# A change to a kernel

A Trainium2 kernel in Tile. Each change is traced through the code before it is run; then its result is given, and at the end why.

## The inputs

The reference program's inputs, by name, type and shape:

~~~text
x: float32 [4096, 256]
adj: int32 [4096, 4096]
L0_gnn_W1: float32 [8, 256, 32]
L0_gnn_a1: float32 [8, 64]
L0_gnn_W2: float32 [8, 256, 32]
L0_gnn_a2: float32 [8, 64]
L1_gnn_w_qkv: float32 [256, 768]
L1_gnn_w_proj: float32 [256, 256]
L1_gnn_b_proj: float32 [256]
L1_gnn_w1: float32 [256, 1024]
L1_gnn_b1: float32 [1024]
L1_gnn_w2: float32 [1024, 256]
L1_gnn_b2: float32 [256]
L1_gnn_g1: float32 [256]
L1_gnn_be1: float32 [256]
L1_gnn_g2: float32 [256]
L1_gnn_be2: float32 [256]
~~~

## The kernel

This version passes the check below. Parts that the changes do not touch are left out, as marked.

~~~python
from contextlib import ExitStack
import concourse.bass as bass
import concourse.tile as tile
from concourse import mybir
from concourse.masks import make_identity
from concourse._compat import with_exitstack
F32 = mybir.dt.float32
BF = mybir.dt.bfloat16
F16 = mybir.dt.float16
F8 = mybir.dt.float8e4
# ... lines 11 to 16 stand in the diff
PSUM = bass.MemoryType.PSUM
DRAM = bass.MemoryType.DRAM
P = 128
BIG = 2.0**100
# ... lines 21 to 23 left out
def general_layers(
    ctx: ExitStack,
    tc: tile.TileContext,
    x: bass.AP,
    adj: bass.AP,
# ... lines 29 to 44 left out
):
    nc = tc.nc
    N, D = x.shape
    H, _, O = gat_w1.shape
    F = w1.shape[1]
    NT = N // P
    DC = D // P
    FC = F // P
    NB = 512
    NNB = N // NB
    TB = NB // P
    MC = 8
    NMC = NT // MC
    HC = P // O
# ... lines 59 to 61 left out
    const = ctx.enter_context(tc.tile_pool(name="const", bufs=1))
# ... lines 63 to 69 left out
    ident = const.tile([P, P], BF, name="ident")
# ... lines 71 to 73 left out
    KR = 2 * H + 1
# ... lines 75 to 86 left out
    with tc.tile_pool(name="ps_x", bufs=4, space=PSUM) as ps_x:
        for q in range(NT // 4):
# ... lines 89 to 92 left out
            for c in range(DC):
                pt = ps_x.tile([P, NB], F32, name="pt")
# ... lines 95 to 104 left out
    def to_rows(dst, cols, k, ps_pool):
        for q in range(NT // 8):
            pr = ps_pool.tile([KR, 8, P], BF, name="pr", tag="turn")
# ... lines 108 to 128 left out
    def row_peaks(peak, t, v, score, ps_pool, pool):
        part = pool.tile([P, H, NNB], F32, name="part")
        for w in range(NNB):
            cols = slice(w * NB, (w + 1) * NB)
            for hp in range(H // 2):
                ps = ps_pool.tile([P, 2, NB], F32, name="ps_peak")
# ... lines 135 to 140 left out
    def shift_rows(peak, tops, ps_pool, pool):
        cols = pool.tile([P, NT, KR], BF, name="shift_cols")
# ... lines 143 to 170 left out
    def gat_layer(src_t, dst_t, w, a, first):
        with ExitStack() as layer:
            prep = layer.enter_context(tc.tile_pool(name="prep", bufs=1))
            w_ext = prep.tile([P, DC, D + 2 * H], F32, name="w_ext")
# ... lines 175 to 199 left out
            with ExitStack() as scope:
                rows = scope.enter_context(tc.tile_pool(name="rows", bufs=3))
                work = scope.enter_context(tc.tile_pool(name="peak_work", bufs=2))
                once = scope.enter_context(tc.tile_pool(name="peak_once", bufs=1))
                ps_t = scope.enter_context(tc.tile_pool(name="ps_t", bufs=2, space=PSUM))
# ... lines 205 to 229 left out
                stage = None
                for t in range(NT):
                    v = load_rows(rows, t, first)
                    if first:
                        if t % 2 == 0:
                            stage = work.tile([P, NT, 2 * P], BF, name="stage")
                        for q in range(NT // 8):
                            pt = ps_t.tile([P, 8, P], BF, name="pv", tag="turn")
                            for m in range(8):
                                mt = 8 * q + m
# ... lines 240 to 243 left out
                        if t % 2 == 1:
                            at = t // 2 % 2 * 2 * P
# ... lines 246 to 255 left out
            vals = layer.enter_context(tc.tile_pool(name="vals", bufs=1))
            biases = layer.enter_context(tc.tile_pool(name="biases", bufs=5))
            work = layer.enter_context(tc.tile_pool(name="gat_work", bufs=2))
            tail = layer.enter_context(tc.tile_pool(name="gat_tail", bufs=1))
            ps_s = layer.enter_context(tc.tile_pool(name="ps_s", bufs=2, space=PSUM))
            ps_a = layer.enter_context(tc.tile_pool(name="ps_a", bufs=2, space=PSUM))
            ps_m = layer.enter_context(tc.tile_pool(name="ps_m", bufs=2, space=PSUM))
            v_sb = new_values(vals, "v_sb")
            for t in range(NT):
                pv = ps_m.tile([P, NB], F32, name="misc")
# ... lines 266 to 315 left out
                            ps = ps_s.tile([P, 2, NB], F32, name="ps")
# ... lines 317 to 383 left out
    wts = ctx.enter_context(tc.tile_pool(name="wts", bufs=1))
    vals = ctx.enter_context(tc.tile_pool(name="t_vals", bufs=1))
    ln = ctx.enter_context(tc.tile_pool(name="ln", bufs=1))
# ... lines 387 to 391 left out
    g1_sb = by_feature(g1, DC, "g1_sb")
    be1_sb = by_feature(be1, DC, "be1_sb")
# ... lines 394 to 399 left out
    wp_sb = wts.tile([P, DC, D], F32, name="wp_sb")
# ... lines 401 to 438 left out
    with tc.tile_pool(name="qkv_w", bufs=1) as qkv_w, tc.tile_pool(
        name="ps_q", bufs=4, space=PSUM
    ) as ps_q:
        wq_sb = qkv_w.tile([P, DC, 3 * D], F32, name="wq_sb")
        nc.sync.dma_start(wq_sb, w_qkv.rearrange("(c p) e -> p c e", p=P))
        for nb in range(NNB):
            cols = slice(nb * NB, (nb + 1) * NB)
# ... lines 446 to 462 left out
            for t in range(TB):
                pv = ps_q.tile([P, NB], F32, name="misc")
# ... lines 465 to 475 left out
    with ExitStack() as scope:
        rows = scope.enter_context(tc.tile_pool(name="t_rows", bufs=3))
        work = scope.enter_context(tc.tile_pool(name="t_peak_work", bufs=2))
        once = scope.enter_context(tc.tile_pool(name="t_peak_once", bufs=1))
        ps_p = scope.enter_context(tc.tile_pool(name="t_ps_p", bufs=3, space=PSUM))
        ps_t = scope.enter_context(tc.tile_pool(name="t_ps_t", bufs=2, space=PSUM))
# ... lines 482 to 498 left out
    work = ctx.enter_context(tc.tile_pool(name="t_work", bufs=2))
    tail = ctx.enter_context(tc.tile_pool(name="t_tail", bufs=1))
    ps_s = ctx.enter_context(tc.tile_pool(name="t_ps_s", bufs=2, space=PSUM))
    ps_a = ctx.enter_context(tc.tile_pool(name="t_ps_a", bufs=2, space=PSUM))
    ps_m = ctx.enter_context(tc.tile_pool(name="t_ps_m", bufs=2, space=PSUM))
    for nb in range(NNB):
        cols = slice(nb * NB, (nb + 1) * NB)
# ... lines 506 to 509 left out
        for c in range(DC):
            den = ln.tile([P, NB], F32, name="t_den", tag="dev")
            for hp in range(c * HC // 2, (c + 1) * HC // 2):
                av = ps_a.tile([P, NB], F32, name="av")
                for mt in range(NT):
                    ps = ps_s.tile([P, 2, NB], F32, name="ps")
# ... lines 516 to 560 left out
        HB = NB // 2
        for u in range(2):
# ... lines 563 to 576 left out
            for t in range(HB // P):
                at = u * HB + t * P
# ... lines 579 to 604 left out
class Checks:
    def __init__(self, nc, pool, n):
        self.nc = nc
        self.ok = pool.tile([P, n], F32, name="checks")
        nc.vector.memset(self.ok, 1.0)
        self.n = 0
    def column(self, rows=P):
        self.n += 1
        return self.ok[:rows, self.n - 1 : self.n]
    def below(self, pool, values, bound):
        top = pool.tile([P, 1], F32, name="check_top", tag="check_top")
        self.nc.vector.tensor_reduce(
            top, values, AX.X, ALU.max, apply_absolute_value=True
        )
        self.nc.vector.tensor_scalar(self.column(), top, bound, None, op0=ALU.is_le)
    def above(self, pool, values, bound):
        low = pool.tile([values.shape[0], 1], F32, name="check_low", tag="check_low")
        self.nc.vector.tensor_reduce(low, values, AX.X, ALU.min)
        self.nc.vector.tensor_scalar(
            self.column(values.shape[0]), low, bound, None, op0=ALU.is_ge
# ... lines 625 to 631 stand in the diff
    def __init__(self, nc, blocks, tiles):
        self.nc, self.blocks, self.tiles = nc, blocks, tiles
    def load(self, to, at, cols=slice(None)):
        end = at + to.shape[1]
        for block, start, n in zip(self.blocks, block_starts(self.tiles), self.tiles):
            a, b = max(at, start), min(end, start + n)
            if a < b:
                self.nc.sync.dma_start(
                    to[:, a - at : b - at, :],
                    block[(a - start) * P : (b - start) * P, cols].rearrange(
# ... lines 642 to 645 left out
def graph_attention(
# ... lines 647 to 650 left out
    mask_d,
    weights,
    checks: Checks,
):
    nc = tc.nc
    N = adj.shape[0]
    H, D, O = weights[0][0].shape
    DC = D // P
    NT = N // P
    NL = len(weights)
    STARTS = [block_starts(tiles) for tiles in TILES]
    BT = max(max(tiles) for tiles in TILES)
# ... lines 663 to 670 stand in the diff
    BW = 6 * VW
    dram = ctx.enter_context(tc.tile_pool(name="g_dram", bufs=1, space=DRAM))
    s_d = [dram.tile([H, N], F32, name=f"s_d{l}") for l in range(NL)]
    keep = ctx.enter_context(tc.tile_pool(name="g_keep", bufs=1))
    some = ctx.enter_context(tc.tile_pool(name="g_some", bufs=2))
    mask_p = ctx.enter_context(tc.tile_pool(name="g_mask", bufs=11))
    stage_p = ctx.enter_context(tc.tile_pool(name="g_stage", bufs=2))
    rows_p = ctx.enter_context(tc.tile_pool(name="g_rows", bufs=3))
    t_p = ctx.enter_context(tc.tile_pool(name="g_t", bufs=3))
    s_p = ctx.enter_context(tc.tile_pool(name="g_s", bufs=2))
    ep = ctx.enter_context(tc.tile_pool(name="g_ep", bufs=1))
    ps = ctx.enter_context(tc.tile_pool(name="g_ps", bufs=1, space=PSUM))
    ident = keep.tile([P, P], BF, name="g_ident")
# ... lines 684 to 692 stand in the diff
    once = keep.tile([P, P], F8, name="g_once")
    nc.scalar.activation(once, ident, AF.Identity, saturate=False)
# ... lines 695 to 746 stand in the diff
            nc.sync.dma_start(
                L.w_ext[:, c, 0:D].rearrange("p (h o) -> p h o", o=O),
                w[:, c * P : (c + 1) * P, :].rearrange("h p o -> p h o"),
            )
        a_sb = rows_p.tile([P, H, 2, O], F32, name="g_rows")
        nc.sync.dma_start(
            a_sb.rearrange("p h s o -> p (h s o)"), spread(a, [[0, P], [1, H * 2 * O]])
        )
        wa = rows_p.tile([P, H, O], F32, name="g_rows")
        for c in range(DC):
            for s in range(2):
                nc.vector.tensor_tensor(
                    wa,
                    L.w_ext[:, c, 0:D].rearrange("p (h o) -> p h o", o=O),
# ... lines 761 to 763 left out
                nc.vector.tensor_reduce(
                    L.w_ext[:, c, D + s * H : D + (s + 1) * H], wa, AX.X, ALU.add
                )
        L.negd = keep.tile([P, NT, H], F32, name=f"g_negd{l}")
        L.r = keep.tile([P, NT, H], F32, name=f"g_r{l}")
        L.tops = keep.tile([P, NT], F32, name=f"g_tops{l}")
        L.ft = {}
        layers.append(L)
    def features(l, q):
        L = layers[l]
        x_nat = rows_p.tile([P, G, D], F32, name="g_rows")
# ... lines 775 to 781 stand in the diff
                )
# ... lines 783 to 789 stand in the diff
                L.w_ext[:, c, D : D + H],
                L.ft[q][:, c, :],
                start=(c == 0),
                stop=(c == DC - 1),
            )
        sr = rows_p.tile([H, HB], F32, name="g_rows")
        nc.scalar.copy(sr, pr[:H, :])
# ... lines 797 to 803 stand in the diff
                L.ft[q][:, c, t * P : (t + 1) * P],
                L.w_ext[:, c, :],
                start=(c == 0),
                stop=(c == DC - 1),
            )
        at = G * q + t
        nc.vector.tensor_scalar(
            L.negd[:, at, :], pv[:, D + H : D + 2 * H], -1.0, None, op0=ALU.mult
        )
        nc.scalar.activation(L.r[:, at, :], pv[:, D : D + H], AF.Exp, scale=LRELU - 1.0)
        nc.vector.tensor_reduce(
            L.tops[:, at : at + 1], pv[:, :D], AX.X, ALU.max, apply_absolute_value=True
        )
        prod = some.tile([P, H, 2, V1], F32, name="g_prod")
        big = some.tile([P, 2, H], F32, name="g_big")
        for i in range(2):
            nc.scalar.activation(big[:, i, :], L.negd[:, at, :], AF.Exp, scale=(-1.0, -LRELU)[i])
            nc.vector.tensor_scalar(prod[:, :, i, O], big[:, i, :], UP, None, op0=ALU.mult)
        nc.vector.tensor_tensor(
            prod[:, :, :, :O],
            pv[:, :D].rearrange("p (h o) -> p h o", o=O).unsqueeze(2).to_broadcast([P, H, 2, O]),
            prod[:, :, :, O : O + 1].to_broadcast([P, H, 2, O]),
            op=ALU.mult,
        )
# ... lines 828 to 834 stand in the diff
            (L.tops, VALUE_MAX),
            (L.negd.rearrange("p t h -> p (t h)"), DST_MAX),
# ... lines 837 to 850 stand in the diff
            later.pop(0)()
    def s_fetch(l, nb, p):
        s_b = s_p.tile([P, 2, W], F32, name="s_b")
        first, n = STARTS[l][nb] * P, TILES[l][nb] * P
        for j in range(2):
# ... lines 856 to 881 stand in the diff
        first = STARTS[l][nb]
        at = slice(first, first + n)
        cols = slice(2 * p * O, (2 * p + 2) * O)
        held = {}
# ... lines 886 to 888 left out
        def block(name, last):
            return ep.tile([P, BT, 2, last], F32, name=name)[:, :n]
        def step_load():
            held["x"] = block("e_x", O)
            rows[l].load(held["x"].rearrange("p t j o -> p t (j o)"), first, cols)
        def step_sum():
            y = block("e_y", V1)
            halves = ev[0][:, : 2 * n]
# ... lines 897 to 901 left out
            for j in range(2):
                over = broad[:, :, 0, j * V1 : (j + 1) * V1]
                nc.vector.tensor_tensor(y[:, :, j, :], over, sums[j][1], op=ALU.subtract)
            nc.vector.tensor_tensor(
                y, y, L.r[:, at, 2 * p : 2 * p + 2].unsqueeze(3).to_broadcast(wide), op=ALU.mult
            )
            for j in range(2):
                nc.vector.tensor_tensor(y[:, :, j, :], y[:, :, j, :], sums[j][0], op=ALU.add)
            held["y"] = y
        def step_divide():
            y = held["y"]
            checks.above(ep, y[:, :, :, O].rearrange("p t j -> p (t j)"), GAT_DEN_MIN)
            inv = ep.tile([P, BT, 2], F32, name="e_inv")[:, :n]
            nc.vector.reciprocal(inv, y[:, :, :, O])
            z = block("e_z", O)
            nc.vector.tensor_tensor(
                z, y[:, :, :, :O], inv.unsqueeze(3).to_broadcast([P, n, 2, O]), op=ALU.mult
            )
            ex = block("e_ex", O)
            nc.scalar.activation(ex, z, AF.Exp)
            held["z"], held["ex"] = z, ex
        def step_out():
            z, ex, x = (held[k].rearrange("p t j o -> p (t j o)") for k in ("z", "ex", "x"))
            nc.vector.tensor_scalar(ex, ex, 1.0, -1.0, op0=ALU.min, op1=ALU.add)
            nc.vector.scalar_tensor_tensor(ex, z, 0.0, ex, op0=ALU.max, op1=ALU.add)
            nc.vector.tensor_tensor(ex, ex, x, op=ALU.add)
            nc.sync.dma_start(
                rows[l + 1].blocks[nb][:, cols].rearrange("(t p) d -> p t d", p=P),
                held["ex"].rearrange("p t j o -> p t (j o)"),
            )
        later.extend([step_load, step_sum, step_divide, step_out])
    groups = [
        (l, nb, p, g)
        for l in range(NL)
        for nb in range(len(TILES[l]))
        for p in range(H // 2)
        for g in range(NG)
    ]
# ... lines 940 to 1019 stand in the diff
            banks = -(-2 * tiles // 3)
            acc = [ps.tile([P, 512], F32, name=f"bank{k}") for k in range(banks)]
            place = []
            for n in range(tiles):
# ... lines 1024 to 1026 left out
                spots.append((k, BW if k < banks - 1 else 2 * VW * (2 * tiles - 3 * k) + (n - k) * VW))
                place.append(spots)
            until = [max(n for n in range(tiles) for k, _ in place[n] if k == b) for b in range(banks)]
            opened = set()
        if g == NG - 1:
            ev = (
                ep.tile([P, 2 * BT, 2 * VW], F32, name="ev_broad"),
# ... lines 1034 to 1040 stand in the diff
                over = heads.rearrange("p j (k v) -> p k j v", k=2)[:, :, :, V1:]
                (k_m, o_m), (k_0, o_0), (k_1, o_1) = place[n]
                todo = [
                    (k_0, acc[k_0][:, o_0 : o_0 + 2 * VW], s_of_m[0], heads[:, 0, :]),
                    (k_1, acc[k_1][:, o_1 : o_1 + VW], s_of_m[1], heads[:, 1, :VW]),
                    (k_1, acc[k_1][:, o_1 : o_1 + VW], s_of_m[1], heads[:, 1, VW:]),
                    (
                        k_m,
                        acc[k_m][:, o_m : o_m + 2 * VW].rearrange(
                            "p (k j v) -> p k j v", k=2, j=2
                        ),
                        masks[l, nb][g][:, w, m, at],
# ... lines 1053 to 1061 stand in the diff
                for k in range(banks):
                    if until[k] == n:
                        a, b = 3 * k, min(3 * k + 3, 2 * tiles)
                        nc.scalar.copy(
                            ev[0][:, a:b].rearrange("p s v -> p (s v)"),
                            acc[k][:, : (b - a) * 2 * VW],
                        )
                        a, b = k, k + 1 if k < banks - 1 else tiles
                        start_at = BW if k < banks - 1 else 2 * VW * (2 * tiles - 3 * k)
                        nc.scalar.copy(
# ... lines 1072 to 1084 stand in the diff
@with_exitstack
def unshifted_transformer(
    ctx: ExitStack,
    tc: tile.TileContext,
    rows,
    mask_d,
    w_qkv: bass.AP,
    w_proj: bass.AP,
# ... lines 1093 to 1103 left out
):
    nc = tc.nc
    N, D = out.shape
    DC = D // P
    F = w1.shape[1]
    FC = F // P
    NT = N // P
    NB = 512
    NNB = N // NB
    TB = NB // P
    MC = 8
    HC = 4
    O = P // HC
    SCALE = O**-0.5
    QI = HC * NB // P
# ... lines 1119 to 1124 left out
    wts = ctx.enter_context(tc.tile_pool(name="u_wts", bufs=1))
# ... lines 1126 to 1130 left out
    g1_sb = by_feature(g1, DC, "u_g1")
    be1_sb = by_feature(be1, DC, "u_be1")
# ... lines 1133 to 1166 left out
    def turned(res, gamma, beta, ln, ps_pool):
        hn = ln.tile([P, DC, NB], F32, name="ln_cols")
        for c in range(DC):
            pt = ps_pool.tile([P, NB], F32, name="misc")
            for t in range(TB):
                nc.tensor.transpose(
                    pt[:, t * P : (t + 1) * P], res[:, t, c * P : (c + 1) * P], ident_f
                )
            nc.scalar.activation(
                hn[:, c, :],
                pt,
                AF.Identity,
                bias=beta[:, c : c + 1],
                scale=gamma[:, c : c + 1],
            )
# ... lines 1182 to 1189 stand in the diff
                nc.sync.dma_start(
# ... lines 1191 to 1200 stand in the diff
            def ready(nb):
                xs = some.tile([P, TB, D], F32, name="u_x")
# ... lines 1203 to 1218 stand in the diff
                            nc.tensor.matmul(
                                pq,
                                wq_sb[:, k, i * D + c * P : i * D + (c + 1) * P],
                                hn[:, k, :],
# ... lines 1223 to 1225 left out
                        nc.scalar.copy(halves[:, 0, c, :], pq)
                        nc.vector.tensor_tensor(
                            halves[:, 1, c, :], pq, halves[:, 0, c, :], op=ALU.subtract
                        )
                    for kind in range(2):
                        nc.sync.dma_start(
# ... lines 1232 to 1239 stand in the diff
                        nc.tensor.matmul(
                            pv[:, :D],
                            hn[:, k, t * P : (t + 1) * P],
                            wq_sb[:, k, 2 * D : 3 * D],
                            start=(k == 0),
# ... lines 1245 to 1270 stand in the diff
            ps = ps_s.tile([P, 2, NB], F32, name="u_ps")
            for j in range(2):
                h = c * HC + 2 * u + j
                nc.tensor.matmul(
                    ps[:, j, :],
                    k_st[:, h, mt * P : (mt + 1) * P],
                    q_st[:, h, :],
# ... lines 1278 to 1280 left out
            nc.scalar.activation(ps, ps, AF.Exp, scale=SCALE)
# ... lines 1282 to 1309 left out
        def quad_end(nb, c):
            at = nb * DC + c
            cols = slice(nb * NB, (nb + 1) * NB)
# ... lines 1313 to 1318 left out
            def step_invert():
                inv = tail.tile([P, QI], F32, name="u_inv")
                nc.vector.reciprocal(inv, dens[:, at, :])
                nc.sync.dma_start(spread(inv_d[at], [[QI, P], [1, QI]]), inv)
            def step_spread():
                wide = tail.tile([P, NB], F32, name="u_wide")
                for j in range(HC):
                    nc.sync.dma_start(
                        wide[j * O : (j + 1) * O, :],
                        spread(inv_d[at, j : j + 1, :], [[0, O], [1, NB]]),
                    )
                sums_of["wide"] = wide
            def step_out():
                num = sums_of.pop((nb, c))
                nc.vector.tensor_tensor(num, num, sums_of["wide"], op=ALU.mult)
                nc.sync.dma_start(att_d[c, :, cols], num)
            later.extend([step_load, step_invert, step_spread, step_out])
# ... lines 1336 to 1344 stand in the diff
            if i < len(units):
                nb, c, mt = units[i]
                if c == DC - 1 and mt % MC == 2 and nb + 1 < NNB:
                    if mt < MC:
                        load_queries(nb + 1)
                    load_chunk(nb + 1, mt // MC)
                es_of[i] = [weights(*units[i], 0)]
            if 0 <= i - 2 < len(units):
                weigh(*units[i - 2], es_of[i - 2])
            if i < len(units):
                es_of[i].append(weights(*units[i], 1))
                if i % 2 == 1:
                    both_of[i] = []
                    for u in range(HC // 2):
                        both = work.tile([P, 2, NB], F32, name="u_both", bufs=6)
                        nc.gpsimd.tensor_tensor(both, es_of[i - 1][u], es_of[i][u], op=ALU.add)
                        both_of[i].append(both)
            if i >= 5 and i % 2 == 1:
                total(*units[i - 4], both_of.pop(i - 4))
            if i % 2 == 0 and later:
                later.pop(0)()
        while later:
# ... lines 1367 to 1383 stand in the diff
        nc.sync.dma_start(w2_sb, w2.rearrange("(c p) e -> p c e", p=P))
        inside = big.tile(list(dens.shape), F32, name="u_inside")
        nc.vector.tensor_scalar(inside, dens, DEN_MIN, DEN_MAX, op0=ALU.max, op1=ALU.min)
        nc.vector.tensor_tensor(inside, inside, dens, op=ALU.is_equal)
        nc.vector.tensor_reduce(checks.column(), inside, AX.XY, ALU.min)
# ... lines 1389 to 1412 left out
        for nb in range(NNB):
# ... lines 1414 to 1432 left out
            for t in range(TB):
                at = t * P
# ... lines 1435 to 1460 left out
):
    nc = tc.nc
    N, D = x.shape
    flags = ctx.enter_context(tc.tile_pool(name="flags", bufs=1))
    count = flags.tile([1, 1], I32, name="unsafe")
    with ExitStack() as scope:
        dram = scope.enter_context(tc.tile_pool(name="layers_d", bufs=1, space=DRAM))
        rows = [Rows(nc, [x], [N // P])]
        for l, tiles in enumerate(TILES):
            blocks = [
# ... lines 1471 to 1473 left out
        mask_d = [
            dram.tile([N // 512, P, 4 * 512], U8, name=f"mask{i}") for i in range(N // 512)
        ]
        some = scope.enter_context(tc.tile_pool(name="checks_p", bufs=1))
        checks = Checks(nc, some, 64)
        graph_attention(tc, adj, rows, mask_d, [(gat_w1, gat_a1), (gat_w2, gat_a2)], checks)
        unshifted_transformer(tc, rows[2], mask_d, *rest, checks)
        held = some.tile([P, 1], F32, name="held")
# ... lines 1482 to 1484 left out
        with tc.tile_pool(name="ps_held", bufs=1, space=PSUM) as ps_h:
# ... lines 1486 to 1497 left out
def kernel(**inputs):
# ... lines 1499 to 1505 left out
    for name in _INS:
        a = _np.ascontiguousarray(inputs[name])
        arrays[f"in_{name}_dram"] = a
        args.append(
            nc.dram_tensor(
# ... lines 1511 to 1513 left out
    for i, (shape, dtype) in enumerate(_OUTS):
        dt = _mybir.dt.from_np(_np.dtype(dtype))
        args.append(nc.dram_tensor(f"out_{i}_dram", shape, dt, kind="ExternalOutput").ap())
# ... lines 1517 to 1521 left out
~~~

## The check

Each version is built for the chip and then run in the instruction-level simulator with its race detector on. The run must end, and the outputs must be finite and agree with the reference within bounds. A version can fail by a data race, a semaphore race, a deadlock, NaN or inf, wrong values, a read of memory that it has not written, or a refusal by the build. The simulator fills memory that was never written with NaN and refuses most reads of bytes that still belong to an earlier tile. Tile gives a tile its slot at its first write; tiles of one tag take their slots in the order in which the code first writes them, while other ready work may be reordered; a deadlock over slots is found when the kernel is built. The race detector takes semaphore waits and drains, with what follows from them, as order. Queue order serves between TensorE's matmuls and transposes, except in the row-tile case below; on another engine it does not order a compute instruction's write after an earlier compute instruction's read, whatever the distance. It also counts as data races, when nothing orders them, two engines on one PSUM bank and 32-partition quadrant, reads included; two matmuls from different row tiles of one tiling mode into one bank and quadrant; and two Pool instructions in which different Q7 cores both read or both write the same 16 partitions, the cores being counted from each operand's start partition. A wait on an engine's compute instruction covers its earlier compute instructions. Most reads of SBUF or PSUM bytes last written under another tensor's name are refused, padding included.

## Change 1, to the kernel above

~~~diff
--- before.py
+++ after.py
@@ -11,6 +11,7 @@
 I32 = mybir.dt.int32
 I8 = mybir.dt.int8
 U8 = mybir.dt.uint8
+U16 = mybir.dt.uint16
 AF = mybir.ActivationFunctionType
 ALU = mybir.AluOpType
 AX = mybir.AxisListType
@@ -625,7 +626,7 @@
         )
 def spread(src, ap):
     return bass.AP(tensor=src.tensor, offset=src.offset, ap=ap)
-TILES = ((4, 4, 8, 8, 8), (8, 8, 8, 8))
+TILES = ((8, 8, 8, 8), (8, 8, 8, 8))
 def block_starts(tiles):
     return [sum(tiles[:i]) for i in range(len(tiles))]
 class Rows:
@@ -663,8 +664,8 @@
     W = BT * P
     HB = 512
     NW = W // HB
-    MC = 8
     G = 4
+    PER = HB // P
     NG = NT // G
     V1 = O + 1
     VW = 2 * V1
@@ -684,9 +685,15 @@
     make_identity(nc, ident)
     ident_f = keep.tile([P, P], F32, name="g_ident_f")
     make_identity(nc, ident_f)
+    ident_h = keep.tile([P, P], F16, name="g_ident_h")
+    nc.vector.tensor_copy(ident_h, ident)
     vst = [keep.tile([P, G, H, 2 * VW], F16, name=f"vst{q}") for q in range(NG)]
     def turn_bank(shape, dtype):
         return ps.tile(shape, dtype, name="turn", tag="turn", bufs=2)
+    spare = []
+    def spare_bank():
+        spare.append(0)
+        return ps.tile([P, 512], F32, name=f"bank{(len(spare) - 1) % 6}")
     tiny = keep.tile([P, 2], F16, name="g_tiny")
     nc.vector.memset(tiny, 2.0**-10)
     nc.vector.tensor_scalar(tiny, tiny, 2.0**-10, None, op0=ALU.mult)
@@ -695,52 +702,71 @@
     pt = turn_bank([P, HB], F32)
     nc.tensor.matmul(pt[:, 0:2], once, tiny, start=True, stop=True)
     nc.vector.tensor_scalar(checks.column(), pt[:, 0:1], 2.0**-20, None, op0=ALU.is_equal)
+    bits = keep.tile([P, P], F16, name="g_bits")
+    seen = keep.tile([P, 3], F32, name="g_seen")
+    for at, pattern in ((0, 0x38), (32, 0x8000), (64, 0x3880), (96, 0x80)):
+        nc.vector.memset(bits[at : at + 32].bitcast(U16), pattern)
+    pt = turn_bank([P, P], F16)
+    nc.tensor.transpose(pt, bits, ident_h)
+    for k, pattern in enumerate((0x38, 0x8000, 0x3880)):
+        nc.vector.tensor_scalar(
+            seen[:, k : k + 1], pt[:, 32 * k : 32 * k + 1].bitcast(U16), float(pattern), None,
+            op0=ALU.is_equal,
+        )
+    nc.vector.tensor_reduce(checks.column(), seen, AX.X, ALU.min)
     masks = {}
-    def mask_loads(w, k, t):
-        r = rows_p.tile([P, MC * P], I32, name="g_rows")
-        at = w * HB + t * P
-        nc.sync.dma_start(r, adj[at : at + P, k * MC * P : (k + 1) * MC * P])
-        return r
-    staged = {}
-    def mask_turn(w, k, t, r):
-        if t == 0:
-            if w == 0:
-                staged[0] = mask_p.tile([P, 2, G, HB], F8, name="mask")
-                views = [staged[0][:, i : i + 1] for i in range(2)]
-                masks.setdefault((0, 0), []).extend(views)
-            else:
-                staged[0] = stage_p.tile([P, 2, G, HB], F8, name="stage")
-        v = rows_p.tile([P, MC, P], BF, name="adj_bf", bufs=2)
+    loaded, clipped, built = {}, {}, {}
+    def mask_load(nb, c, i):
+        r = rows_p.tile([P, 2, G * P], I32, name="g_rows")
+        at = STARTS[0][nb] * P + i * 2 * P
+        nc.sync.dma_start(
+            r,
+            adj[at : at + 2 * P, c * G * P : (c + 1) * G * P].rearrange("(k r) m -> k r m", r=2),
+        )
+        loaded[nb, c, i] = r
+    def mask_clip(nb, c, i):
+        v = rows_p.tile([P, G * P, 2], F8, name="adj_8", bufs=4)
+        load_ahead(1)
         nc.vector.tensor_scalar(
-            v.rearrange("p m s -> p (m s)"), r, 1.0, -(2.0**-30), op0=ALU.min, op1=ALU.max
-        )
-        pt = turn_bank([P, MC, P], BF)
-        for m in range(MC):
-            nc.tensor.transpose(pt[:, m, :], v[:, m, :], ident)
-        nc.scalar.activation(
-            staged[0].rearrange("p i g n -> p (i g) n")[:, :, t * P : (t + 1) * P],
-            pt,
-            AF.Identity,
+            v.rearrange("p m r -> p r m"),
+            loaded.pop((nb, c, i)),
+            1.0,
+            -(2.0**-30),
+            op0=ALU.min,
+            op1=ALU.max,
             saturate=False,
         )
-        if t == HB // P - 1:
+        clipped[nb, c, i] = v.rearrange("p m r -> p (m r)").bitcast(F16)
+    def mask_turn(nb, c, i):
+        if i == 0:
+            pool, name = (mask_p, "mask") if nb == 0 else (stage_p, "stage")
+            built[nb, c] = pool.tile([P, NW, G, HB], F8, name=name)
+            if nb == 0:
+                masks.setdefault((0, 0), []).append(built[nb, c])
+        v = clipped.pop((nb, c, i))
+        pt = turn_bank([P, G, P], F16)
+        for m in range(G):
+            nc.tensor.transpose(pt[:, m, :], v[:, m * P : (m + 1) * P], ident_h)
+        to = built[nb, c][:, i // 2].bitcast(U16)
+        nc.scalar.activation(to[:, :, i % 2 * P : (i % 2 + 1) * P], pt.bitcast(U16), AF.Copy)
+        if i % 2 == 1:
+            w = STARTS[0][nb] // PER + i // 2
             nc.sync.dma_start(
-                mask_d[w][2 * k : 2 * k + 2].rearrange("c p n -> p c n"),
-                staged[0].rearrange("p i g n -> p i (g n)").bitcast(U8),
+                mask_d[w][c], built[nb, c][:, i // 2].rearrange("p g n -> p (g n)").bitcast(U8)
             )
     def mask_fetch(l, nb, c):
         b = mask_p.tile([P, NW, G, HB], F8, name="mask")
-        first = STARTS[l][nb] * P // HB
-        n = TILES[l][nb] * P // HB
-        for i in range(n):
+        first = STARTS[l][nb] // PER
+        for i in range(NW):
             nc.sync.dma_start(
                 b[:, i].rearrange("p g n -> p (g n)").bitcast(U8), mask_d[first + i][c]
             )
-        masks.setdefault((l, nb), []).append(b[:, :n])
+        masks.setdefault((l, nb), []).append(b)
     class Layer:
         pass
     layers = []
-    for l, (w, a) in enumerate(weights):
+    def weights_of(l):
+        w, a = weights[l]
         L = Layer()
         L.w_ext = keep.tile([P, DC, D + 2 * H], F32, name=f"g_w_ext{l}")
         for c in range(DC):
@@ -775,7 +801,7 @@
         rows[l].load(x_nat, G * q)
         L.ft[q] = stage_p.tile([P, DC, HB], F32, name="g_ft", tag="stage")
         for c in range(DC):
-            pt = turn_bank([P, HB], F32)
+            pt = spare_bank()
             for t in range(G):
                 nc.tensor.transpose(
                     pt[:, t * P : (t + 1) * P], x_nat[:, t, c * P : (c + 1) * P], ident_f
@@ -783,7 +809,7 @@
             nc.scalar.copy(L.ft[q][:, c, :], pt)
     def term_rows(l, q):
         L = layers[l]
-        pr = turn_bank([P, HB], F32)
+        pr = spare_bank()
         for c in range(DC):
             nc.tensor.matmul(
                 pr[:H, :],
@@ -797,7 +823,7 @@
         nc.sync.dma_start(s_d[l][:, q * HB : (q + 1) * HB], sr)
     def values(l, q, t):
         L = layers[l]
-        pv = turn_bank([P, 512], F32)
+        pv = spare_bank()
         for c in range(DC):
             nc.tensor.matmul(
                 pv[:, : D + 2 * H],
@@ -828,7 +854,7 @@
         part = prod.rearrange("p h i v -> p h (i v)")
         halves = vst[q][:, t].rearrange("p h (k v) -> p h k v", k=2)
         nc.scalar.copy(halves[:, :, 0, :], part)
-        nc.vector.tensor_tensor(halves[:, :, 1, :], part, halves[:, :, 0, :], op=ALU.subtract)
+        nc.gpsimd.tensor_tensor(halves[:, :, 1, :], part, halves[:, :, 0, :], op=ALU.subtract)
     def check_values(l):
         L = layers[l]
         for values_, bound in (
@@ -837,14 +863,6 @@
             (L.r.rearrange("p t h -> p (t h)"), R_MAX),
         ):
             checks.below(some, values_, bound)
-    def preparation(l, q):
-        steps = [lambda: (term_rows(l, q), values(l, q, 0))]
-        steps += [lambda t=t: values(l, q, t) for t in range(1, G)]
-        if q + 1 < NG:
-            steps.insert(0, lambda: features(l, q + 1))
-        else:
-            steps.append(lambda: check_values(l))
-        return steps
     later = []
     def take(n=1):
         for _ in range(min(n, len(later))):
@@ -856,26 +874,27 @@
             row = s_d[l][2 * p + j : 2 * p + j + 1, first : first + n]
             nc.sync.dma_start(s_b[:, j, :n], spread(row, [[0, P], [1, n]]))
         return s_b
-    def compare(l, nb, p, g, s_b):
-        L = layers[l]
-        nw = TILES[l][nb] * P // HB
-        t8 = t_p.tile([P, 2, NW, G, HB], F8, name="t8")
-        for i in range(G):
-            mt = g * G + i
+    def compare(i):
+        l, nb, p, g = groups[i]
+        L, s_b = layers[l], s_of[l, nb, p]
+        t8 = s8[i] = t_p.tile([P, 2, NW, G, HB], F8, name="t8")
+        def step(k):
+            mt = g * G + k
             for j in range(2):
-                to = t8[:, j, :nw, i, :]
-                s = s_b[:, j, : nw * HB].rearrange("p (w n) -> p w n", n=HB)
+                to = t8[:, j, :, k, :]
+                s = s_b[:, j, :].rearrange("p (w n) -> p w n", n=HB)
                 negd = L.negd[:, mt, 2 * p + j : 2 * p + j + 1]
-                if j == 1 or mt % MC == MC - 1:
+                if j == 1 or mt % 8 == 7:
                     nc.scalar.activation(to.bitcast(I8), s, AF.Sign, bias=negd, scale=-1.0)
                 else:
                     nc.vector.tensor_scalar(to, s, negd, None, op0=ALU.is_ge, saturate=False)
-        both = t8[:, :, :nw].rearrange("p j w g n -> p j (w g n)").bitcast(I32)
-        mask = masks[l, nb][g].rearrange("p w g n -> p (w g n)").bitcast(I32)
-        nc.vector.tensor_tensor(
-            both, both, mask.unsqueeze(1).to_broadcast(list(both.shape)), op=ALU.bitwise_and
-        )
-        return t8
+        def mask():
+            both = t8.rearrange("p j w g n -> p j (w g n)").bitcast(I32)
+            m32 = masks[l, nb][g].rearrange("p w g n -> p (w g n)").bitcast(I32)
+            nc.vector.tensor_tensor(
+                both, both, m32.unsqueeze(1).to_broadcast(list(both.shape)), op=ALU.bitwise_and
+            )
+        return [lambda k=k: step(k) for k in range(G)] + [mask]
     def pair_end(l, nb, p, ev):
         L = layers[l]
         n = TILES[l][nb]
@@ -940,80 +959,80 @@
     per_block = H // 2 * NG
     turns = {}
     for nb in range(1, len(TILES[0])):
-        first, n = STARTS[0][nb] * P // HB, TILES[0][nb] * P // HB
-        units = [
-            (first + i, k, t) for k in range(NT // MC) for i in range(n) for t in range(HB // P)
-        ]
-        since, until = (NG, 3 * NG) if nb == 1 else (0, 3 * NG + 3)
+        units = [(nb, c, k) for c in range(NG) for k in range(2 * NW)]
+        since = (nb - 1) * per_block + (NG if nb == 1 else 0)
+        until = nb * per_block - 4
         for u, unit in enumerate(units):
-            at = (nb - 1) * per_block + since + u * (until - since) // len(units)
-            turns.setdefault(at, []).append(unit)
-    ordered = [u for i in sorted(turns) for u in turns[i]]
-    loaded = {}
-    AHEAD = 2
-    def load_turns(n):
-        while ordered and n > 0:
-            u = ordered.pop(0)
-            loaded[u] = mask_loads(*u)
-            n -= 1
+            turns.setdefault(since + u * (until - since) // len(units), []).append(unit)
+    own = [(0, c, k) for c in range(NG) for k in range(2 * NW)]
+    for c in range(5, NG):
+        turns[c - 5] = own[2 * NW * c : 2 * NW * (c + 1)]
+    coming = own[: 5 * 2 * NW] + [u for i in sorted(turns) for u in turns[i]]
     s_of = {}
     s8 = {}
     def following(l, nb):
         if nb + 1 < len(TILES[l]):
             return l, nb + 1
         return (l + 1, 0) if l + 1 < NL else None
-    def beside(i):
+    def load_ahead(n):
+        for _ in range(min(n, len(coming))):
+            mask_load(*coming.pop(0))
+    def fetches(i):
         l, nb, p, g = groups[i]
         if g == 2:
             nxt = (l, nb, p + 1) if p + 1 < H // 2 else (l, nb + 1, 0)
             if nxt[1] < len(TILES[l]):
                 s_of[nxt] = s_fetch(*nxt)
-        for u in turns.get(i, ()):
-            mask_turn(*u, loaded.pop(u))
-            load_turns(1)
         if p + 1 == H // 2 and following(l, nb):
             for c in ((0, 1, 2), (), (), (3,), (4,), (5,), (6,), (7,))[g]:
                 mask_fetch(*following(l, nb), c)
-    def prepare(i):
-        if i < len(groups):
-            l, nb, p, g = groups[i]
-            s8[i] = compare(l, nb, p, g, s_of[l, nb, p])
-    slots = []
-    per = HB // P
-    first_units = [(0, k, t) for k in range(NT // MC) for t in range(per)]
+    def begin(l, first):
+        if l == 0:
+            weights_of(0)
+        features(l, 0)
+        queue = own[: 2 * NW * 5] if l == 0 else []
+        if l == 0:
+            load_ahead(2)
+        for q in range(NG):
+            if q + 1 < NG:
+                features(l, q + 1)
+            units = queue[2 * NW * (q - 3) : 2 * NW * (q - 2)] if q >= 3 else []
+            term_rows(l, q)
+            for t in range(G):
+                values(l, q, t)
+                if units:
+                    mask_clip(*units[t])
+                    if t > 0:
+                        mask_turn(*units[t - 1])
+            if units:
+                mask_turn(*units[-1])
+            take()
+            if q == 1:
+                s_of[l, 0, 0] = s_fetch(l, 0, 0)
+            if q in (5, 6):
+                for step in compare(first + q - 5):
+                    step()
+        check_values(l)
     ev = acc = None
+    ordered = {mybir.EngineType.PE, mybir.EngineType.Activation, mybir.EngineType.DVE}
+    ctx.enter_context(tc.manual_schedule(engines=ordered))
     for i, (l, nb, p, g) in enumerate(groups):
-        start = nb == 0 and p == 0
-        if start and g == 0:
-            features(l, 0)
-            for q in range(2):
-                for step in preparation(l, q):
-                    step()
-            while l > 0 and later:
-                take()
-            if l == 0:
-                own = [mask_loads(*u) for u in first_units[:AHEAD]]
-                for j in range(per):
-                    mask_turn(*first_units[j], own.pop(0))
-                    own.append(mask_loads(*first_units[j + AHEAD]))
-            s_of[l, 0, 0] = s_fetch(l, 0, 0)
-            for step in preparation(l, 2):
-                step()
-            prepare(i)
-            prepare(i + 1)
-        if start and g + 3 < NG:
-            slots = preparation(l, g + 3)
-        beside(i)
-        if start and l == 0 and g % 2 == 0 and g + 2 < NG:
-            for j in range(per):
-                u = (g // 2 + 1) * per + j
-                mask_turn(*first_units[u], own.pop(0))
-                if u + AHEAD < len(first_units):
-                    own.append(mask_loads(*first_units[u + AHEAD]))
-                else:
-                    load_turns(1)
-        if not (i + 2 < len(groups) and groups[i + 2][1:] in ((0, 0, 0), (0, 0, 1))):
-            prepare(i + 2)
+        if nb == 0 and p == 0 and g == 0:
+            begin(l, i)
+        if l + 1 < NL and nb == 1 and p == 0 and g == 0:
+            weights_of(l + 1)
+        fetches(i)
+        ahead = []
+        if i + 2 < len(groups) and groups[i + 2][1:] not in ((0, 0, 0), (0, 0, 1)):
+            ahead = compare(i + 2)
+        side = [lambda u=u: mask_turn(*u) for u in turns.get(i, ()) if u in clipped]
+        late = [u for u in turns.get(i, ()) if u not in clipped]
+        for u in late:
+            side += [lambda u=u: mask_clip(*u), lambda u=u: mask_turn(*u)]
+        side.append(take)
+        if i >= NG - 6:
+            for u in turns.get(i + 1, ()):
+                side.append(lambda u=u: mask_clip(*u))
         t8 = s8.pop(i)
         tiles = TILES[l][nb]
         if g == 0:
@@ -1034,7 +1053,7 @@
                 ep.tile([P, BT, VW], F32, name="ev_narrow"),
             )
         for n in range(tiles):
-            w, at = n // per, slice(n % per * P, (n % per + 1) * P)
+            w, at = n // PER, slice(n % PER * P, (n % PER + 1) * P)
             for m in range(G):
                 s_of_m = [t8[:, j, w, m, at] for j in range(2)]
                 heads = vst[g][:, m, 2 * p : 2 * p + 2]
@@ -1053,9 +1072,9 @@
                         over,
                     ),
                 ]
-                for i_, (k, to, left, right) in enumerate(todo):
+                for at_, (k, to, left, right) in enumerate(todo):
                     last = g == NG - 1 and m == G - 1 and until[k] == n
-                    last = last and all(k != other[0] for other in todo[i_ + 1 :])
+                    last = last and all(k != other[0] for other in todo[at_ + 1 :])
                     nc.tensor.matmul(to, left, right, start=k not in opened, stop=last)
                     opened.add(k)
             if g == NG - 1:
@@ -1072,13 +1091,14 @@
                             ev[1][:, a:b].rearrange("p s v -> p (s v)"),
                             acc[k][:, start_at : start_at + (b - a) * VW],
                         )
-            if slots:
-                slots.pop(0)()
-        while slots:
-            slots.pop(0)()
+            due = len(side) * (n + 1) // tiles - len(side) * n // tiles
+            for _ in range(due):
+                side.pop(0)()
+            if n % 2 == 0 or n == tiles - 1:
+                if ahead:
+                    ahead.pop(0)()
         if g == NG - 1:
             pair_end(l, nb, p, ev)
-        take()
     take(len(later))
 DEN_MIN = 1e-20
 DEN_MAX = 1e20
@@ -1182,8 +1202,11 @@
         return hn
     with ExitStack() as scope:
         vals = scope.enter_context(tc.tile_pool(name="u_vals", bufs=1))
+        k_st = vals.tile([P, DC * HC, N], F16, name="u_k")
         v_sb = vals.tile([P, NT, D], F32, name="u_v")
-        k_st = vals.tile([P, DC * HC, N], F16, name="u_k")
+        blocks = scope.enter_context(tc.tile_pool(name="u_blocks", bufs=2))
+        masks = scope.enter_context(tc.tile_pool(name="u_masks", bufs=5))
+        block_tiles = {}
         def stack(to, i, order, cols):
             for a, kind in enumerate(order):
                 first = half_d[i, kind, 0, 0:1, cols]
@@ -1191,10 +1214,23 @@
                     to[a * O : (a + 1) * O],
                     spread(first, [[N, O], [O * N, DC * HC], [1, NB]]),
                 )
+        def load_queries(nb):
+            q_st = blocks.tile([P, DC * HC, NB], F16, name="u_q")
+            stack(q_st, 0, (0, 1, 0, 1), slice(nb * NB, (nb + 1) * NB))
+            block_tiles[nb] = q_st, []
+        def load_chunk(nb, k):
+            b = masks.tile([P, MC, NB], U8, name="u_mask")
+            nc.sync.dma_start(
+                b.rearrange("p (c m) n -> p c (m n)", c=2),
+                mask_d[nb][2 * k : 2 * k + 2].rearrange("c p n -> p c n"),
+            )
+            block_tiles[nb][1].append(b)
         with ExitStack() as qkv:
             qkv_w = qkv.enter_context(tc.tile_pool(name="u_qkv_w", bufs=1))
             some = qkv.enter_context(tc.tile_pool(name="u_qkv", bufs=2))
-            ln = qkv.enter_context(tc.tile_pool(name="u_ln", bufs=3))
+            ln = qkv.enter_context(tc.tile_pool(name="u_ln", bufs=2))
+            lnc = qkv.enter_context(tc.tile_pool(name="u_lnc", bufs=2))
+            hv = qkv.enter_context(tc.tile_pool(name="u_hv", bufs=3))
             ps_q = qkv.enter_context(tc.tile_pool(name="u_ps_q", bufs=8, space=PSUM))
             wq_sb = qkv_w.tile([P, DC, 3 * D], F32, name="u_wq")
             nc.sync.dma_start(wq_sb, w_qkv.rearrange("(c p) e -> p c e", p=P))
@@ -1203,16 +1239,16 @@
                 rows.load(xs, nb * TB)
                 return normed(xs, ln)
             standing = {nb: ready(nb) for nb in range(2)}
-            across = turned(standing.pop(0), g1_sb, be1_sb, ln, ps_q)
+            across = turned(standing.pop(0), g1_sb, be1_sb, lnc, ps_q)
             for nb in range(NNB):
                 cols = slice(nb * NB, (nb + 1) * NB)
                 hn = across
                 if nb + 2 < NNB:
                     standing[nb + 2] = ready(nb + 2)
                 if nb + 1 < NNB:
-                    across = turned(standing.pop(nb + 1), g1_sb, be1_sb, ln, ps_q)
+                    across = turned(standing.pop(nb + 1), g1_sb, be1_sb, lnc, ps_q)
                 for i in (1, 0):
-                    halves = some.tile([P, 2, DC, NB], F16, name="u_halves")
+                    halves = hv.tile([P, 2, DC, NB], F16, name="u_halves")
                     for c in range(DC):
                         pq = ps_q.tile([P, NB], F32, name="misc")
                         for k in range(DC):
@@ -1232,8 +1268,6 @@
                             half_d[i, kind, :, :, cols].rearrange("c p n -> p c n"),
                             halves[:, kind],
                         )
-                    if i == 1:
-                        stack(k_st[:, :, cols], 1, (0, 0, 1, 1), cols)
                 for t in range(TB):
                     pv = ps_q.tile([P, NB], F32, name="misc")
                     for k in range(DC):
@@ -1245,26 +1279,20 @@
                             stop=(k == DC - 1),
                         )
                     nc.scalar.copy(v_sb[:, nb * TB + t, :], pv[:, :D])
-        blocks = scope.enter_context(tc.tile_pool(name="u_blocks", bufs=2))
-        masks = scope.enter_context(tc.tile_pool(name="u_masks", bufs=5))
+                for b in (nb - 1,) if nb + 1 < NNB else (nb - 1, nb):
+                    if b >= 0:
+                        at = slice(b * NB, (b + 1) * NB)
+                        stack(k_st[:, :, at], 1, (0, 0, 1, 1), at)
+                    if b == 0:
+                        load_queries(0)
+                if 2 <= nb < 2 + NT // MC:
+                    load_chunk(0, nb - 2)
         work = scope.enter_context(tc.tile_pool(name="u_work", bufs=10))
         tail = scope.enter_context(tc.tile_pool(name="u_tail", bufs=1))
         ps_s = scope.enter_context(tc.tile_pool(name="u_ps_s", bufs=3, space=PSUM))
         ps_a = scope.enter_context(tc.tile_pool(name="u_ps_a", bufs=1, space=PSUM))
-        block_tiles = {}
         sums_of = {}
         later = []
-        def load_queries(nb):
-            q_st = blocks.tile([P, DC * HC, NB], F16, name="u_q")
-            stack(q_st, 0, (0, 1, 0, 1), slice(nb * NB, (nb + 1) * NB))
-            block_tiles[nb] = q_st, []
-        def load_chunk(nb, k):
-            b = masks.tile([P, MC, NB], U8, name="u_mask")
-            nc.sync.dma_start(
-                b.rearrange("p (c m) n -> p c (m n)", c=2),
-                mask_d[nb][2 * k : 2 * k + 2].rearrange("c p n -> p c n"),
-            )
-            block_tiles[nb][1].append(b)
         def weights(nb, c, mt, u):
             q_st, chunks = block_tiles[nb]
             mask = chunks[mt // MC][:, mt % MC, :].unsqueeze(1).to_broadcast([P, 2, NB])
@@ -1336,9 +1364,6 @@
         units = [(nb, c, mt) for nb in range(NNB) for c in range(DC) for mt in range(NT)]
         es_of = {}
         both_of = {}
-        load_queries(0)
-        for k in range(NT // MC):
-            load_chunk(0, k)
         ordered = {mybir.EngineType.PE, mybir.EngineType.Activation, mybir.EngineType.DVE}
         scope.enter_context(tc.manual_schedule(engines=ordered))
         for i in range(len(units) + 5):
@@ -1367,17 +1392,17 @@
             later.pop(0)()
     with ExitStack() as scope:
         big = scope.enter_context(tc.tile_pool(name="u_big", bufs=1))
+        ln = scope.enter_context(tc.tile_pool(name="u_ln2", bufs=2))
         tail = scope.enter_context(tc.tile_pool(name="u_ff", bufs=2))
-        ln = scope.enter_context(tc.tile_pool(name="u_ln2", bufs=2))
         ps_m = scope.enter_context(tc.tile_pool(name="u_ps_m", bufs=8, space=PSUM))
+        wp_sb = big.tile([P, DC, D], F32, name="u_wp")
+        nc.sync.dma_start(wp_sb, w_proj.rearrange("(c p) e -> p c e", p=P))
         def by_row(src, name):
             t = big.tile([P, D], F32, name=name)
             nc.sync.dma_start(t, spread(src, [[0, P], [1, D]]))
             return t.unsqueeze(1).to_broadcast([P, TB, D])
         bp_sb = by_row(b_proj, "u_bp")
         b2_sb = by_row(b2, "u_b2")
-        wp_sb = big.tile([P, DC, D], F32, name="u_wp")
-        nc.sync.dma_start(wp_sb, w_proj.rearrange("(c p) e -> p c e", p=P))
         w1_sb = big.tile([P, DC, F], F32, name="u_w1")
         nc.sync.dma_start(w1_sb, w1.rearrange("(c p) f -> p c f", p=P))
         w2_sb = big.tile([P, FC, D], F32, name="u_w2")
~~~

### Trace

1. Hunks in order.
   - A `U16` alias is added.
   - `TILES` for layer 0 becomes `(8, 8, 8, 8)`.
   - `MC` goes and `PER` = 4 comes.
   - `ident_h`, `spare_bank` (PSUM tags `bank0`..`bank5`), `bits` and `seen` are added, with a self-test transpose.
   - Mask building is split into `mask_load` (tag `g_rows`), `mask_clip` (tag `adj_8`, bufs 4) and `mask_turn` (tags `mask`, `stage`, `turn`).
   - The weight loop becomes `weights_of(l)`, which writes tiles named `g_rows`.
   - `features`, `term_rows` and `values` move to `spare_bank`; one subtract moves to Pool.
   - `compare` returns a list of steps.
   - Scheduling is redone with `turns`, `own`, `coming`, `begin`, and a `manual_schedule` over PE, Activation and DVE.
   - In the transformer, the `u_q` and `u_mask` loads move earlier and the `k_st` loads later, new pools `u_lnc` and `u_hv` appear, and `w_proj` loads earlier.

2. Self-test: does the data match? `bits` is filled in four 32-partition parts as U16, so all 128 rows are written before the transpose. `pt[:, 32*k]` gives the pattern of partition 32k, namely 0x38, 0x8000 and 0x3880. The transpose output is unit-step and of even length, so, as the Trainium skill's PSUM page states for 2-byte transposes, each element lands at its own address. The compare writes SBUF columns 0 to 2, and the reduce reads three written columns.

3. Mask values: is the byte order right? `mask_load` places rows 2k and 2k+1 on partition k. `mask_clip` writes `p m r`, so one F16 word holds rows 2k (low) and 2k+1 (high) for column m. After the transpose, partition m holds word k, and as bytes n = 2k + r. With i=1, `to[:, :, 128:256]` covers bytes 256 to 511 of the 512, that is rows 256 to 511. Unit i=3 goes to `i // 2` = 1, second half. The values are 1.0 (0x38) or a tiny negative rounding to 0x80, the patterns the self-test carries. The layout holds.

4. PSUM: `banks = -(-16 // 3)` = 6, so `bank0`..`bank5` plus two `turn` banks make eight, and `% 6` keeps `spare_bank` on the same tags. `begin(1)` takes them after the last copies of `acc` in code order. No new bank appears.

5. Mask readiness: are blocks fetched before they are stored? The group length per pair is `NG`, with NT = 32, G = 4, NG = 8. The eight-way tuple in `fetches` fits NG = 8. Taking H // 2 = 4, `per_block` = 32. For nb=1, since = 8 and until = 28, with 32 units; unit u runs at 8 + u*20//32. Chunk 2 ends with u=11 at group 14, and its fetch is at group 24. Chunk 7 ends at group 27, and its fetch is at 31. Stores precede fetches in code, and the DRAM tiles carry the dependency.

6. Tag `g_rows`, pool `rows_p` with `bufs=3`: who holds slots? In `begin(0)`, `weights_of(0)` writes `a_sb` and `wa` before any mask load, so two slots serve. Then `load_ahead(2)` leaves two loaded tiles waiting. During q = 0, 1, 2 the third slot serves `x_nat` and then `sr`, one after another. The `x_nat` of q+1 is consumed by PE transposes and `sr` by its DMA, neither waiting on a clip, so this phase advances.

7. The steady count. Each `mask_clip` does `load_ahead(1)`, then `loaded.pop(...)`. So two tiles wait before a clip, three for its duration, and two afterwards, as long as `coming` is not empty. `coming` holds 20 + 12 + 96 = 128 units. After the 20 clips of `begin(0)`, 22 are loaded and 20 clipped. Two remain waiting.

8. Group order of clips: groups 0, 1, 2 clip c=5, 6, 7 as `late` units (12 more, so 32). From `if i >= NG - 6`, the units of `turns` at i+1 are clipped at i; group 7 clips those of group 8. By the end of group 31 all of nb=1 is clipped (64), plus the units of group 32: u*28//32 = 0 for u = 0, 1, so 66 clipped and 68 loaded. The loaded tiles for units 66 and 67 still wait, since their turns come at group 33 and later.

9. Now group 32, the first with nb=1, p=0, g=0: `if l + 1 < NL and nb == 1 and p == 0 and g == 0: weights_of(l + 1)`. Inside, `a_sb = rows_p.tile(..., name="g_rows")` is written by a DMA, and then `wa = rows_p.tile([P, H, O], F32, name="g_rows")` is first written by `nc.vector.tensor_tensor(wa, L.w_ext..., ...)`. Do these share the tag with `mask_load`? The latter says `name="g_rows"` too, and `g_ft` joining tiles named `stage` by `tag="stage"` shows that the name serves as tag.

10. Are there enough slots? Units 66 and 67 hold two, and they were first written earlier in tag order. `a_sb` takes the third. `a_sb` is needed by the very multiply that writes `wa` (lines 761 to 763 are left out, but `wa` is reduced into the a-dependent columns `D + s * H`, and `a_sb` has no other use printed). So `wa` needs a fourth slot.

11. Can something free one first? Units 66 and 67 are released only by their `mask_clip`, a `nc.vector.tensor_scalar`. Those clips are traced after `weights_of(1)`: `side` is built further down in group 32. DVE is in `ordered`, and `ctx.enter_context(tc.manual_schedule(engines=ordered))` stands before the group loop, so DVE takes its instructions as written. The multiply into `wa` stands ahead of the clips and waits for a slot that only a later DVE instruction releases. `a_sb` cannot be released before that multiply either. The cycle is closed.

12. Would a different H undo it? Group `per_block` is reached with two units waiting as long as nb=2 and nb=3 still have units, and `TILES[0]` has four blocks. At its first group `coming` still holds most of their 64 units. The count does not depend on H.

13. Remaining places, briefly. `adj_8` holds at most about two clipped tiles ahead, of four. The Pool subtract reads `part` and `halves` in SBUF, which Pool may touch. In `begin(1)`, one `take()` per q drains the final pair's four steps by q=3, before `features(1, 6)` at q=5 loads the last block. In the transformer, `load_chunk(0, nb - 2)` fills four of five `u_mask` slots, and `stack` for block b runs after the `half_d` stores in code. No other fault emerges.

14. Weighing: the slot cycle on `g_rows` at group 32 needs no particular timing and is met when the kernel is built, ahead of any race or value. The one reservation is that `manual_schedule` itself is not printed; its `engines` argument and set name say in-order. The forecast is a deadlock over slots.

Verdict before the run: it deadlocks (chance of passing: 6 in 100).

### Result

The version deadlocked.

~~~text
DeadlockException: Deadlock detected!
Tile e_x_7480 (needed by I-7481, InstDMACopy from kernel.py::640) is waiting for a slot of tag 'e_x' (without tag= or offset=, a tile's tag is its name) of pool 'g_ep' (bufs=1); all of that tag's slots are held by e_x_6235.
Tile s_b_7711 (needed by I-7712, InstDMACopy from kernel.py::875) is waiting for a slot of tag 's_b' (without tag= or offset=, a tile's tag is its name) of pool 'g_s' (bufs=2); all of that tag's slots are held by s_b_5213, s_b_6465.
Tile g_rows_6134 (needed by I-6135, InstTensorTensor from kernel.py::784) is waiting for a slot of tag 'g_rows' (without tag= or offset=, a tile's tag is its name) of pool 'g_rows' (bufs=3); all of that tag's slots are held by g_rows_6045, g_rows_6125, g_rows_6132.
If the tiles on a line above must be live at the same time, raise bufs= for their tag or give some of them another tag.
  line 1542, in kernel: with _tile.TileContext(nc) as tc:
~~~

## Trying a fix

Steps 9 to 11 found this fault. The third message line is the root: g_rows_6134, waiting in InstTensorTensor I-6135, is `wa`; holders 6045 and 6125 fit the two waiting mask loads, 6132 fits `a_sb`. A repair must give `wa` a slot outside the three; `g_prod` has two idle then.

~~~diff
--- before.py
+++ after.py
@@ -779,5 +779,5 @@
             a_sb.rearrange("p h s o -> p (h s o)"), spread(a, [[0, P], [1, H * 2 * O]])
         )
-        wa = rows_p.tile([P, H, O], F32, name="g_rows")
+        wa = some.tile([P, H, O], F32, name="g_wa", tag="g_prod")
         for c in range(DC):
             for s in range(2):
~~~

`wa` takes a slot whose earlier `prod` tiles end with layer 0's `values`, so the multiply can run and release `a_sb`; the next `mask_clip` then finds its third slot. `wa` is smaller than `prod`, so no space is added. The `e_x` and `s_b` waits look like followers of the stopped DVE order. The risk is a second fault in the long reordered schedule or the transformer that this deadlock hid. Chance of passing: 77 in 100.

The patched version read memory that it had not written, or went out of bounds.

~~~text
RuntimeError: Attempt to read data for sbuf tensor mask_1116 (id: 173) accessed memory that's partially uninitialized
~~~

### A second try, on top of the first

The deadlock is gone, so the first cause stands; a fault it hid shows. The simulator refuses a read of `mask_1116`, partly unwritten. `due` recomputes `len(side)` after each `side.pop(0)()`, so its shares no longer add up. Group 0 has four late units: eight clip and turn steps plus `take`, nine. Over eight tiles the shares are 1, 1, 1, 1, 1, 1, 0, 1: seven run, and the list is then dropped with the fourth `mask_turn` and `take` in it. Unit (0, 5, 3) never writes its 256 columns nor its store. Groups 1 and 2 do the same to chunks 6 and 7; five steps also leave one over. `mask_1116` is likely one of these chunks. The repair can fix the count once per group. The `ahead` pops do add up to five.

~~~diff
--- before.py
+++ after.py
@@ -1053,4 +1053,5 @@
                 ep.tile([P, BT, VW], F32, name="ev_narrow"),
             )
+        steps = len(side)
         for n in range(tiles):
             w, at = n // PER, slice(n % PER * P, (n % PER + 1) * P)
@@ -1092,5 +1093,5 @@
                             acc[k][:, start_at : start_at + (b - a) * VW],
                         )
-            due = len(side) * (n + 1) // tiles - len(side) * n // tiles
+            due = steps * (n + 1) // tiles - steps * n // tiles
             for _ in range(due):
                 side.pop(0)()
~~~

With a fixed count the shares telescope to `steps`, so every turn, clip and `take` runs, and chunks 5 to 7 are complete two groups or more before their compare steps are traced. Pre-clips now all happen in their own group, holding at most about two of four `adj_8` slots, and `coming` is empty long before `begin(1)`. The risk is a later fault, in layer 1 or the transformer, that the run never reached. Chance of passing: 80 in 100.

The patched version passed the check.

The patch cures both faults. The second run had already shown the deadlock gone; the last confirms that, with one count for all eight trips, the check passes. The first try's "must" is too strict: preparing layer 1's weights ahead of the mask loads, as before the change, also avoids this cycle. The last run does not show which chunk `mask_1116` was, so "likely" stands, and the patched version was not run on a chip. Nothing of the change is given up: `wa` only takes turns with `prod` in `g_prod`, `a_sb` stays among the mask loads, and the `ahead` pops need no mending.

## Why change 1 failed

Two rules decide the case. Tiles of one tag share its `bufs` slots, and an engine held in written order cannot wait for a slot that only its own later instruction frees; this comes from the code and the first message. Where a list is emptied inside a loop that works out its shares from the list's current length, entries can be left over that never run; shares counted from its first length, or a drain after the loop, avoid that; this is plain arithmetic, and the second run refused the read that it left unwritten.

Before the change both layers' weights were prepared ahead of every mask load, and `graph_attention` had no `manual_schedule`. The old loop popped one entry of `slots` per tile and then drained the rest with `while slots:`, so no step could be lost.

The first build stops while the instructions are being ordered, so no program exists and nothing reaches a chip.

The trace in hindsight. The forecast was right. Steps 9 to 11 decided it, and the recounted 22, 66 and 68 hold.

Step 13 is false: "No other fault emerges". The shrinking `len(side)` loses turns in groups 0, 1 and 2, as the second try counts. The second run refused a partly unwritten `mask` tile, and the patched version, which counts once per group, passed.

The same arithmetic makes step 8 wrong that the units of group i+1 are all clipped in group i: by step 5's counts group 8 has five entries and pops four, so its last clip falls to group 9 as a `late` unit. No clip is lost by the end of group 31, so the totals stand. Step 3 leaves out a value: an `adj` of 0 clips to 0.0, byte 0x00.

Step 5 took four head pairs, which the input list gives (H = 8), and step 10 leaned on left-out lines. The first result settles step 14's doubt whether `manual_schedule` holds DVE in order, and step 9's that a name serves as the tag.

To carry over. When the first write of a tile moves to where its engine's order is fixed, count the slots of its tag still held by prefetched tiles, and see whether only later instructions of the same engine free them. Where a list is popped inside a loop that works out its shares from the list's current length, run that arithmetic to the last trip.
